# A change to a kernel

A Trainium2 kernel in raw Bass. Each change is traced through the code before it is run; then its result is given, and at the end why.

## The inputs

From the reference program:

~~~python
kernel_name = 'mk_flamingo_gated_d2_seqx_r8_c51c4e'
~~~

The reference program's inputs, by name, type and shape:

~~~text
x: float32 [8, 128, 512]
ctx_4096: float32 [8, 128, 512]
g_xattn: float32 [2]
g_ffn: float32 [2]
L0_xattn_Wq: float32 [512, 4096]
L0_xattn_Wk: float32 [512, 1024]
L0_xattn_Wv: float32 [512, 1024]
L0_xattn_Wo: float32 [4096, 512]
L0_xattn_q_norm_w: float32 [128]
L0_xattn_k_norm_w: float32 [128]
L0_ffn_A: float32 [8, 16, 512]
L0_ffn_B: float32 [8, 512, 16]
L0_ffn_Wr: float32 [8, 512]
L0_ffn_br: float32 [8]
L1_xattn_Wq: float32 [1536, 512]
L1_xattn_Wk: float32 [384, 512]
L1_xattn_Wv: float32 [384, 512]
L1_xattn_Wo: float32 [512, 1536]
L1_ffn_W_gate: float16 [1792, 512]
L1_ffn_W_up: float16 [1792, 512]
L1_ffn_W_down: float16 [512, 1792]
~~~

## The kernel

This version passes the check below. Parts that the changes do not touch are left out, as marked.

~~~python
from contextlib import ExitStack
import concourse.bass as bass
from concourse import mybir
F32 = mybir.dt.float32
F32R = mybir.dt.float32r
F16 = mybir.dt.float16
BF16 = mybir.dt.bfloat16
ALU = mybir.AluOpType
ACT = mybir.ActivationFunctionType
AX = mybir.AxisListType
P = 128
BATCH, SEQ, D = 8, 128, 512
KC = D // P
NT = BATCH
TOK = BATCH * SEQ
NH = 4
HALF = 4 * SEQ
KV = 2 * SEQ
VS = 4
# ... lines 20 to 22 left out
LW = P + EXPERTS
LORA_GAIN = EXPERTS * 2.0
FF = 1792
MT = FF // P
MD = 8
XS = 2.0 ** 11
# ... lines 29 to 44 left out
N = N0 + L1.groups * NT
GROUPS = L0.groups + L1.groups
def layer_of(n):
    return L0 if n < N0 else L1
def place(n):
    first = N0 - 2 * NT
    if first <= n < N0:
        return L0.groups - 2 + (n - first) % 2, (n - first) // 2
    return divmod(n, NT)
# ... lines 54 to 56 left out
    return 4 * g if g <= L0.groups else 4 * L0.groups + 3 * (g - L0.groups)
def projected(n):
    if n - 1 < N0:
# ... lines 60 to 65 stand in the diff
def beside(n):
    def tile(t):
        return t if 0 <= t < NT else None
    def second(m):
        return tile(m // 2) if m % 2 == 0 else None
    first = N0 - 2 * NT + 3
    return (tile(n + 4) if n + 4 >= 4 and n < 4 else None, second(n - first), second(n - first - 1),
            second(n - first - 2), tile(n - (N - NT) - 3))
# ... lines 74 to 81 left out
def making(kind, g):
# ... lines 83 to 94 left out
    if kind == "kv":
        return b - 14, b - 12, b - 11, (b - 10, b - 9)
    if kind == "q":
# ... lines 98 to 104 stand in the diff
        self.moments = sem("moments")
        self.vareps = sem("vareps")
        self.rstd = sem("rstd")
        self.xn = sem("xn")
        if k in (0, 3):
# ... lines 110 to 119 stand in the diff
            return ctx.enter_context(nc.sbuf_tensor(name, [P, n], dt))
        def sem(name):
            return ctx.enter_context(nc.semaphore(name))
        def chunks(ap, n):
            return ap.rearrange("p (k n) -> p k n", k=n)
        def pair(name, n):
            return tuple(sb(f"{name}_{which}", n, F16)[:, :] for which in ("hi", "lo"))
        NS = len(SETS)
        down_at = []
        def sb_at(name, n, dt=F32):
            down_at.append((nc.sbuf_base + 31) // 32 * 32)
            return sb(name, n, dt)
        xT_all = chunks(sb("xT", 2 * KC * TOK, F16)[:, :], 2 * KC)
        xT = xT_all[:, 0:KC, :], xT_all[:, KC:2 * KC, :]
        cT = tuple(chunks(w, KC) for w in pair("cT", KC * TOK))
        wq0 = sb("wq0", 2 * KC * NH * P, F16)
        wq1 = sb_at("wq1", 2 * KC * NH * P, F16)
        wkv0 = sb("wkv0", 2 * KC * 2 * P, F16)
        wkv1 = sb_at("wkv1", 2 * KC * 2 * P, F16)
# ... lines 139 to 145 stand in the diff
        craw = chunks(stage[:, 0:KC * TOK], KC)
        raw_lw = stage[:, KC * TOK:KC * TOK + KC * LW]
        raw_lb = stage[:, KC * TOK + KC * LW:KC * TOK + KC * LW + D]
        ff_in = nc.alloc_sbuf_tensor_at("ff_in", [P, 2 * KC * FF], F16, offset=stage_at)
        ff_w = [chunks(ff_in[:, i * KC * FF:(i + 1) * KC * FF], KC) for i in range(2)]
        w2 = nc.alloc_sbuf_tensor_at("w2", [P, 10 * KC * 2 * P], F16, offset=stage_at)
# ... lines 152 to 154 left out
        wo = [[w[:, i * NH * D:(i + 1) * NH * D] for i in range(2)] for w in (wo0, wo1, wo2)]
# ... lines 156 to 159 left out
        oT = [sb(f"oT{i}", 2 * NH * P, F16)[:, :].rearrange("p (w c q) -> p w c q", w=2, c=NH) for i in range(2)]
# ... lines 161 to 164 left out
        turned = sb("turned", 2 * 2 * NH * KV, F16)
# ... lines 166 to 174 left out
        xn = [sb(f"xn{i}", D)[:, :] for i in range(2)]
        xt = chunks(sb("x", NT * D)[:, :], NT)
# ... lines 177 to 179 left out
        hT = [tuple(sb(f"hT{i}_{w}", D, F32R)[:, :] for w in ("hi", "lo")) for i in range(2)]
        rows_at = [(nc.sbuf_base + 31) // 32 * 32 + i * 4 * D for i in range(2)]
        hidden = [sb(f"hidden{i}", D)[:, :] for i in range(2)]
# ... lines 183 to 212 left out
        es, ty = chunks(sb("es", 3 * NS)[:, :], 3), chunks(sb("ty", 3 * NS)[:, :], 3)
        ksum, kvar, kr = sb("ksum", 4), sb("kvar", 4), sb("kr", 4)
        qsum, qvar, rq = sb("qsum", 2 * NH), sb("qvar", 2 * NH), sb("rq", 4 * NH)
        mx, nb, sums, sums_in, rs = (sb(name, NH) for name in ("mx", "nb", "sums", "sums_in", "rs"))
        lg, lmx, lsum, lrs = sb("lg", 2 * EXPERTS), sb("lmx", 2), sb("lsum", 2), sb("lrs", 2)
        l_inv, tg_lora = sb("l_inv", 1), sb("tg_lora", 2)
# ... lines 219 to 240 stand in the diff
        in_norm_w, in_gates, in_bias, in_lora = sem("in_norm_w"), sem("in_gates"), sem("in_bias"), sem("in_lora")
        in_ff, in_down_first, in_down = sem("in_ff"), sem("in_down_first"), sem("in_down")
        consts, scalars, tanh_done = sem("consts"), sem("scalars"), sem("tanh_done")
# ... lines 244 to 253 left out
        wkv_hi, wkv_done = sem("wkv_hi"), sem("wkv_done")
        wo_hi, wo_done = sem("wo_hi"), sem("wo_done")
        lw_scaled, lw_done, tg_lora_done = sem("lw_scaled"), sem("lw_done"), sem("tg_lora_done")
        norm = [NormSems(lambda what, k=k: sem(f"norm{k}_{what}"), k) for k in range(4)]
        kv_done, q_done, s_done, pv_done, y_done = (sem(f"{n}_done") for n in ("kv", "q", "s", "pv", "y"))
        ksq_done, kvar_done, kr_done = sem("ksq_done"), sem("kvar_done"), sem("kr_done")
        vhi_done, vlo_done, kn_done = sem("vhi_done"), sem("vlo_done"), sem("kn_done")
        khi_done, klo_done, kturned = sem("khi_done"), sem("klo_done"), sem("kturned")
        qhi_done, qlo_done, qturned = sem("qhi_done"), sem("qlo_done"), sem("qturned")
        qsq_done, qvar_done, rq_done = sem("qsq_done"), sem("qvar_done"), sem("rq_done")
        mx_done, nb_done, exp_done, sc_done, rs_done = (
            sem(n) for n in ("mx_done", "nb_done", "exp_done", "sc_done", "rs_done"))
        phi_done, plo_done = sem("phi_done"), sem("plo_done")
        pturned = [sem(f"pturned{i}") for i in range(2)]
        ohi_done, olo_done, yadd_done = (sem(n) for n in ("ohi_done", "olo_done", "yadd_done"))
# ... lines 269 to 271 left out
        lora_rsum, lora_prob, lora_scaled, lora_turned = (
            sem(f"lora_{n}") for n in ("rsum", "prob", "scaled", "turned"))
        lora_hi, lora_lo, lora_out, lora_added = (sem(f"lora_{n}") for n in ("hi", "lo", "out", "added"))
        ff_gate, ff_sig, ff_up, ff_gated, ff_hidden = (
            sem(f"ff_{n}") for n in ("gate", "sig", "up", "gated", "hidden"))
        ff_hi, ff_lo, ff_down, ff_added = (sem(f"ff_{n}") for n in ("hi", "lo", "down", "added"))
        out_done = sem("out_done")
        def q_src(g):
            L = layer_of_group(g)
            w = a["wq_" + L.name].rearrange("(k p) n -> p k n", p=P)
            return w[:, :, bass.ds((g - L.first0) * L.qw, L.qw)]
        def kv_src(g):
            L = layer_of_group(g)
            w = a["wkv_" + L.name].rearrange("(k p) n -> p k n", p=P)
            return w[:, :, bass.ds((g - L.first0) * L.kvw, L.kvw)]
        def o_src(g):
            L = layer_of_group(g)
# ... lines 289 to 296 left out
        def kv_part(w, g, j):
            L = layer_of_group(g)
# ... lines 299 to 314 left out
        def _(sp):
# ... lines 316 to 318 left out
            def load_x(i, tiles):
                sp.dma_start(xt[:, tiles, :], x_src[:, tiles, :]).then_inc(in_x[i], 16)
            def load_context(i):
                cols = slice(SETS[i][0] * P, SETS[i][1] * P)
                sp.dma_start(craw[:, :, cols], ctx_src[:, :, cols]).then_inc(in_ctx[i], 16)
            def load_q(g):
                L = layer_of_group(g)
                sp.wait_ge(wq_done, KC * g)
                sp.dma_start(chunks(raw_q[:, 0:KC * L.qw], KC), q_src(g)).then_inc(in_q, 16)
            def load_kv(g):
                L = layer_of_group(g)
                sp.wait_ge(wkv_done, 2 * g)
                sp.dma_start(chunks(raw_kv[:, 0:KC * L.kvw], KC), kv_src(g)).then_inc(in_kv, 16)
            def load_o(g):
                L = layer_of_group(g)
                if g >= 1:
                    sp.wait_ge(wo_done, o_blocks(g))
                sp.dma_start(chunks(raw_o[:, 0:L.oc * D], L.oc), o_src(g)).then_inc(in_o, 16)
            def turn(n, i):
                sp.wait_ge(plo_done, NH * n + 2 * i + 2)
                if n >= 2:
                    sp.wait_ge(pv_done, n - 1)
                sp.dma_start_transpose(turned_in[:, n % 2, i], halves[:, i, :]).then_inc(pturned[i], 16)
            def turn_q(n):
                sp.wait_ge(qlo_done, n + 1)
                if n >= 2:
                    sp.wait_ge(s_done, 2 * (n - 1))
                sp.dma_start_transpose(q_half[n % 2], q_rows[:, :]).then_inc(qturned, 16)
            def turn_k(n):
                sp.wait_ge(klo_done, n + 1)
                if n >= 2:
                    sp.wait_ge(s_done, 2 * (n - 1))
# ... lines 351 to 357 stand in the diff
                for c in range(L1.oc):
                    sp.dma_start(o[L1.hd:P, :, c, :], o[rest * c:rest * (c + 1), :, L1.oc, :]).then_inc(omoved[n % 2], 16)
            def step(n):
                S, T = n + 1, n + 3
                norm0, norm1, lora, norm2, norm3 = beside(n)
                if n - 1 >= N0:
                    move_o(n - 1)
                if norm0 is not None:
                    turn_norm(0, norm0)
                if norm1 is not None:
                    turn_norm(1, norm1)
                if norm2 is not None:
                    turn_norm(2, norm2)
# ... lines 371 to 376 stand in the diff
                for kind, load in (("kv", load_kv), ("q", load_q), ("o", load_o)):
                    g = in_step(kind, 0, n)
                    if g is not None:
                        load(g)
                if 70 <= n < 70 + 2 * KC:
                    i, k = divmod(n - 70, KC)
                    sp.dma_start(ff_w[i][:, k, :], a[("gate_t", "up_t")[i]].rearrange("(k p) n -> p k n", p=P)[:, k, :]
                                 ).then_inc(in_ff, 16)
            load_x(0, slice(0, 2))
            sp.dma_start(chunks(raw_kv, KC), kv_src(0)).then_inc(in_kv, 16)
            load_context(0)
            for half, done in enumerate((in_q_first, in_q)):
                k = slice(2 * half, 2 * half + 2)
                sp.dma_start(chunks(raw_q, KC)[:, k, :], q_src(0)[:, k, :]).then_inc(done, 16)
            for w, name in ((q_weight, "q_norm_w"), (k_weight, "k_norm_w")):
                sp.dma_start(w, a[name].partition_broadcast(P)).then_inc(in_norm_w, 16)
            load_context(1)
            load_x(1, slice(2, 4))
            for i, name in enumerate(("g_xattn", "g_ffn")):
                sp.dma_start(gates[:, 2 * i:2 * i + 2], a[name].partition_broadcast(P)).then_inc(in_gates, 16)
# ... lines 397 to 405 left out
            turn(0, 0)
            turn(0, 1)
            turn_k(2)
            turn_q(2)
# ... lines 410 to 418 stand in the diff
                sp.wait_ge(ff_added, t + 1)
                sp.dma_start(out_dst[:, t, :], xt[:, t, :]).then_inc(out_done, 16)
            sp.wait_ge(out_done, 16 * (1 + NT - 4))
        @block.tensor
        def _(pe):
            def mm3(out, w, m, start=False, stop=False):
                pe.matmul(out, w[0], m[0], start=start, stop=False)
                pe.matmul(out, w[0], m[1], start=False, stop=False)
                return pe.matmul(out, w[1], m[0], start=False, stop=stop)
# ... lines 428 to 433 left out
                    pe.transpose(bank[4][:, 0:P], ident[:, :], ident[:, :])
            def norm_turn(k, t):
# ... lines 436 to 447 stand in the diff
                last.then_inc(norm[k].turned, 1)
            def kv_proj(n, sources=(0, 1), first=True, last=True):
                L, (g, t) = layer_of(n), place(n)
                if n >= 2 and first:
                    pe.wait_ge(kn_done, 2 * (n - 1) if n <= 4 else 2 * n)
                if t == 0 and first:
                    pe.wait_ge(wkv_done, 2 * g + 2)
                for i in sources:
                    if n < NT and i == 0:
# ... lines 457 to 462 left out
                    for k in range(KC):
                        done = mm3(out, tile_of((cT, xT)[i], k, t), cols(wkv[set_of_group(g)], kv_cols(g, k)), start=k == 0,
                                   stop=k == KC - 1)
                if last:
                    done.then_inc(kv_done, 1)
            def q_proj(n):
                L, (g, t) = layer_of(n), place(n)
                if n >= 2:
                    before = 1 if n == 2 else n
                    pe.wait_ge(qlo_done, before)
                    if before <= N0:
                        pe.wait_ge(qsq_done, NH * before)
# ... lines 475 to 478 left out
                for k in range(KC):
                    if t == 0:
                        pe.wait_ge(wq_done, KC * g + k + 1)
                    last = mm3(q_bank(n)[:, 0:L.qw], tile_of(xT, k, t), cols(wq[set_of_group(g)], q_cols(g, k)), start=k == 0,
                               stop=k == KC - 1)
                last.then_inc(q_done, 1)
            def scores(n):
                L = layer_of(n)
# ... lines 487 to 490 left out
                for h in range(NH):
                    q = [q_half[n % 2][0:L.hd, c * NH + h, :] for c in range(2)]
                    k = [k_half[n % 2][0:L.hd, 2 * c:2 * c + 2, :].rearrange("p s q -> p (s q)") for c in range(2)]
                    last = mm3(bank[h // 2][:, (h % 2) * KV:(h % 2 + 1) * KV], q, k, start=True, stop=True)
                    if h % 2:
                        last.then_inc(s_done, 1)
            def values(n):
                L = layer_of(n)
                for i in range(2):
                    pe.wait_ge(pturned[i], 16 * (n + 1))
                if n == 0:
                    pe.wait_ge(qlo_done, 2)
                    pe.wait_ge(qsq_done, 2 * NH)
                if n >= 1:
                    pe.wait_ge(olo_done, n)
                for kt in range(2):
                    last = mm3(bank[4][0:L.hd, :], [w[:, kt, 0:L.hd] for w in v[n % VS]],
                               [turned_out[:, n % 2, c, kt] for c in range(2)], start=kt == 0, stop=kt == 1)
                last.then_inc(pv_done, 1)
            def project(n):
                L, (g, t) = layer_of(n), place(n)
                pe.wait_ge(olo_done, n + 1)
                if L is L1:
# ... lines 514 to 525 stand in the diff
                for i in range(n):
                    last = pe.matmul(out, ones[:, :], ssq[:, first + i:first + i + 1], start=i == 0, stop=i == n - 1)
                return last
# ... lines 529 to 549 left out
            def lora_project(t):
                norm_ready(pe, 1, t)
                pe.wait_ge(lw_done, 3)
                for k in range(KC):
                    last = mm3(bank[2][:, 0:LW], tile_of(xT, k, t), [w[:, k * LW:(k + 1) * LW] for w in lw],
                               start=k == 0, stop=k == KC - 1)
                last.then_inc(lora_proj, 1)
# ... lines 557 to 559 left out
            def lora_project_out(t):
# ... lines 561 to 563 left out
                mm3(bank[3][:, :], tT[t % 2], lb, start=True, stop=True).then_inc(lora_out, 1)
            def step(n):
                S, T, Y = n + 1, n + 3, projected(n)
                norm0, norm1, lora, norm2, norm3 = beside(n)
# ... lines 568 to 571 left out
                    lora_project(lora)
                if S < N:
# ... lines 574 to 581 stand in the diff
                    lora_turn(lora)
                values(n)
                if lora is not None:
                    lora_project_out(lora)
            def gate_up(n):
                half, m = divmod(n, MT)
# ... lines 588 to 606 stand in the diff
                                             start=k == 0 and i == 0, stop=k == KC - 1 and i == 1)
                    last.then_inc(done, 1)
            def down(n):
                half, m = divmod(n, MT)
                if n == 0:
                    pe.wait_ge(in_down_first, 32)
                if n == 4:
                    pe.wait_ge(in_down, 80)
                for i, ready in enumerate((ff_hi, ff_lo)):
                    pe.wait_ge(ready, n + 1)
                    for t in range(4):
                        if m == 0 and i == 0 and half == 1:
# ... lines 619 to 626 stand in the diff
                            last.then_inc(ff_down, 1)
            pe.wait_ge(consts, 5)
            awake(22)
            norm_turn(0, 0)
            norm_turn(0, 1)
# ... lines 632 to 649 left out
            pe.wait_ge(norm[0].lo, 1)
# ... lines 651 to 654 left out
            norm_turn(0, 3)
            pe.wait_ge(ssq_o, 2)
            pe.wait_ge(nrm_ctx, 3)
            sum_squares(bank[2][:, SUMS + 3:SUMS + 4], 4, 2).then_inc(sum_o, 1)
            for n in range(N - 3):
# ... lines 660 to 685 stand in the diff
                down(n - 1)
            down(2 * MT - 1)
        @block.scalar
        def _(act):
            def copy(out, in_, scale=1.0):
                return act.activation(out, in_, ACT.Copy, scale=scale)
# ... lines 692 to 704 stand in the diff
                squares(cT[1][:, :, cols], craw[:, :, cols], ssq[:, C_SUM + i:C_SUM + i + 1]).then_inc(ssq_c, 1)
            def context_hi(t):
                i = set_of(t)
                act.wait_ge(cs_done, i + 1)
                copy(cT[0][:, :, t * P:(t + 1) * P], craw[:, :, t * P:(t + 1) * P], cs[:, i:i + 1]).then_inc(ctx_hi, 1)
# ... lines 710 to 752 left out
            def q_hi(n):
                L = layer_of(n)
# ... lines 755 to 757 left out
                copy(q_piece[:, 0, :, 0:L.hd], chunks(q_bank(n)[:, 0:L.qw], NH), QC).then_inc(qhi_done, 1)
# ... lines 759 to 767 left out
            def exps(n, i):
                act.wait_ge(nb_done, 2 * n + i + 1)
                for h in (2 * i, 2 * i + 1):
                    c, s = NH * (n % 4) + h, set_of(place(n)[1])
                    scale = rq[:, c:c + 1] if n < N0 else es[:, place(n)[0] % 3, s:s + 1]
# ... lines 773 to 781 left out
            def o_hi(n):
                L = layer_of(n)
                act.wait_ge(pv_done, n + 1)
                if n >= 2:
                    act.wait_ge(y_done, n - 1)
                copy(oT[n % 2][0:L.hd, 0], chunks(bank[4][0:L.hd, :], NH), 1.0 / PSCALE).then_inc(ohi_done, 1)
# ... lines 788 to 795 left out
            def weight_hi(kind, g, j):
                if kind == "q":
                    act.wait_ge(scale_q, g + 1)
                    sl = q_cols(g, j)
                    copy(wq[set_of_group(g)][0][:, sl], raw_q[:, sl], group_pair(s_q, g)[:, 0:1]).then_inc(wq_hi, 1)
# ... lines 801 to 804 left out
                else:
                    act.wait_ge(scale_o, g + 1)
                    sl = slice(j * D, (j + 1) * D)
                    copy(wo[set_of_group(g)][0][:, sl], raw_o[:, sl], group_pair(s_o, g)[:, 0:1]).then_inc(wo_hi, 1)
            def step(n):
                S, T = n + 1, n + 3
                norm0, norm1, lora, norm2, norm3 = beside(n)
# ... lines 812 to 834 left out
                if norm1 is not None:
                    norm_row_hi(1, norm1)
# ... lines 837 to 841 left out
                if T < N:
                    q_hi(T)
# ... lines 844 to 850 stand in the diff
                    lora_act_hi(lora)
                if S < N:
# ... lines 853 to 856 left out
            norm_hi(0, 0)
# ... lines 858 to 890 left out
            norm_hi(0, 3)
# ... lines 892 to 894 left out
                step(n)
            def sigmoid(n):
# ... lines 897 to 903 stand in the diff
                copy(hT[n % 2][0], hidden[n % 2]).then_inc(ff_hi, 1)
# ... lines 905 to 933 stand in the diff
        @block.vector
        def _(dve):
            def low(out, in_, hi):
                return dve.tensor_tensor(out, in_, hi, ALU.subtract)
            def scaled_low(out, in_, scale, hi):
                return dve.scalar_tensor_tensor(out, in_, scale, hi, ALU.mult, ALU.subtract)
            def norm_stats(k, t):
                if k == 0:
                    dve.wait_ge(in_x[0 if t < 2 else 1 if t < 4 else 2], 16)
                elif k == 1:
                    dve.wait_ge(yadd_done, N0 - 2 * NT + 2 * t + 2)
                elif k == 2:
                    dve.wait_ge(lora_added, t + 1)
                else:
                    dve.wait_ge(yadd_done, N - NT + t + 1)
                dve.bn_stats(stats[:, 6 * t:6 * t + 6], xt[:, t, :]).then_inc(norm[k].stats, 1)
                dve.wait_ge(norm[k].stats, t + 1)
                dve.bn_aggr(moments[:, 2 * t:2 * t + 2], stats[:, 6 * t:6 * t + 6]).then_inc(norm[k].moments, 1)
            def norm_scale(k, t):
                dve.wait_ge(norm[k].rstd, t + 1)
                if k in (1, 2) and t >= 1:
                    dve.wait_ge(norm[k].row_lo, rows_before(k, t))
# ... lines 956 to 967 stand in the diff
                dve.wait_ge(ctx_hi, t + 1)
                scaled_low(cT[1][:, :, sl], craw[:, :, sl], cs[:, set_of(t):set_of(t) + 1], cT[0][:, :, sl]).then_inc(ctx_lo, 1)
            def mean_square(out, total):
                return dve.tensor_scalar(out, total, TINY, NORM2, ALU.max, ALU.mult)
# ... lines 972 to 993 left out
            def alphas(i):
                c = slice(i, i + 1)
                dve.wait_ge(ics_done, i + 1)
                dve.tensor_scalar(alpha[:, 0, c], ics[:, c], XS * VC, VC, ALU.mult, ALU.min).then_inc(alpha_done, 1)
                dve.tensor_scalar(alpha[:, 1, c], cs[:, c], VC / XS, VC, ALU.mult, ALU.min).then_inc(alpha_done, 1)
# ... lines 999 to 1004 left out
            def k_rows_scaled(n):
# ... lines 1006 to 1010 left out
                for i in range(2):
                    out, rows = kn[:, i * L.hd:(i + 1) * L.hd], kv_bank(n)[:, i * L.kvw:i * L.kvw + L.hd]
                    if L is L0:
                        c = 2 * (n % 2) + i
                        dve.scalar_tensor_tensor(out, rows, kr[:, c:c + 1], k_weight, ALU.mult, ALU.mult
                                                 ).then_inc(kn_done, 1)
                    else:
                        dve.tensor_scalar(out, rows, alpha[:, i, s:s + 1], None, ALU.mult).then_inc(kn_done, 1)
            def q_low(n):
                L = layer_of(n)
# ... lines 1021 to 1023 left out
                scaled_low(q_piece[:, 1, :, 0:L.hd], chunks(q_bank(n)[:, 0:L.qw], NH), QC, q_piece[:, 0, :, 0:L.hd]
                           ).then_inc(qlo_done, 1)
            def row_max(n, i):
# ... lines 1027 to 1030 left out
                if n < N0:
                    c = NH * (n % 4) + 2 * i
                    dve.wait_ge(rq_done, n + 1)
                    dve.tensor_tensor(nb[:, pr], mx[:, pr], rq[:, c:c + 2], ALU.mult).then_inc(nb_done, 1)
                else:
                    g, s = place(n)[0], set_of(place(n)[1])
                    dve.wait_ge(es_done, g - L0.groups + 1)
                    dve.tensor_scalar(nb[:, pr], mx[:, pr], es[:, g % 3, s:s + 1], None, ALU.mult).then_inc(nb_done, 1)
            def rows_inverse(n):
                dve.wait_ge(exp_done, NH * n + NH)
                dve.tensor_scalar(sums_in[:, :], sums[:, :], 1.0 / PSCALE, None, ALU.mult).then_inc(sc_done, 1)
# ... lines 1042 to 1050 left out
            def o_low(n):
                L = layer_of(n)
                dve.wait_ge(ohi_done, n + 1)
                o = oT[n % 2][0:L.hd]
                scaled_low(o[:, 1], chunks(bank[4][0:L.hd, :], NH), 1.0 / PSCALE, o[:, 0]).then_inc(olo_done, 1)
            def y_add(n):
# ... lines 1057 to 1063 stand in the diff
                dve.wait_ge(lora_proj, t + 1)
                dve.wait_ge(in_bias, 16)
                dve.wait_ge(tg_lora_done, 3)
                dve.scalar_tensor_tensor(l8, bank[2][:, P:LW], l_inv[:, 0:1], bias_r[:, :], ALU.mult, ALU.add
# ... lines 1068 to 1070 left out
            def lora_scale(t):
# ... lines 1072 to 1075 left out
                dve.tensor_scalar(l8, l8, lrs[:, t % 2:t % 2 + 1], QC, ALU.mult, ALU.mult).then_inc(lora_prob, 1)
                dve.wait_ge(lora_prob, t + 1)
                dve.tensor_tensor(lora_act[t % 2].rearrange("p (h r) -> p h r", h=EXPERTS),
                                  bank[2][:, 0:P].rearrange("p (h r) -> p h r", h=EXPERTS),
                                  l8.rearrange("p (h r) -> p h r", r=1).to_broadcast([P, EXPERTS, RANK]),
                                  ALU.mult).then_inc(lora_scaled, 1)
# ... lines 1082 to 1084 left out
            def lora_add(t):
                dve.wait_ge(lora_out, t + 1)
                dve.scalar_tensor_tensor(xt[:, t, :], bank[3][:, :], tg_lora[:, 1:2], xt[:, t, :],
                                         ALU.mult, ALU.add).then_inc(lora_added, 1)
            def weight_low(kind, g, j):
# ... lines 1090 to 1094 left out
                elif kind == "kv":
                    dve.wait_ge(wkv_hi, 2 * g + j + 1)
                    scaled_low(kv_part(wkv[set_of_group(g)][1], g, j), kv_part(raw_kv, g, j), group_pair((s_k, s_v)[j], g)[:, 0:1],
                               kv_part(wkv[set_of_group(g)][0], g, j)).then_inc(wkv_done, 1)
# ... lines 1099 to 1103 left out
            def step(n):
                S, T, Y = n + 1, n + 3, projected(n)
                norm0, norm1, lora, norm2, norm3 = beside(n)
                next0, next1, _, _, next3 = beside(n + 1)
# ... lines 1108 to 1129 left out
                    v_low(T)
                    k_rows_scaled(T)
                if S < N:
# ... lines 1133 to 1154 stand in the diff
                if lora is not None:
                    lora_add(lora)
                    norm_stats(2, lora)
            norm_stats(0, 0)
            norm_stats(0, 1)
            norm_scale(0, 0)
            norm_scale(0, 1)
# ... lines 1162 to 1171 left out
            dve.tensor_tensor(k_weight, q_weight, k_weight, ALU.mult).then_inc(scalars, 1)
            dve.wait_ge(scalars, 1)
            dve.scalar_tensor_tensor(q_weight, k_weight, -1.0, k_weight, ALU.mult, ALU.max).then_inc(scalars, 1)
# ... lines 1175 to 1186 left out
            dve.tensor_scalar(k_weight, k_weight, w_max[:, 2:3], QSCALE, ALU.mult, ALU.mult).then_inc(scalars, 1)
# ... lines 1188 to 1216 left out
            norm_low(0, 3)
            q_low(2)
            norm_stats(0, 4)
            norm_scale(0, 4)
            dve.wait_ge(tanh_done, 1)
            dve.tensor_scalar(tg[:, 3:4], tg[:, 3:4], 1.0 / (XS * XS), None, ALU.mult).then_inc(scalars, 1)
            for n in range(N - 3):
# ... lines 1224 to 1235 stand in the diff
                low(hT[n % 2][1], hidden[n % 2], hT[n % 2][0].bitcast(F32)).then_inc(ff_lo, 1)
            def ff_add(t):
                dve.wait_ge(ff_down, t + 1)
                dve.wait_ge(scalars, 8)
# ... lines 1240 to 1292 stand in the diff
                hidden_lo(n)
                if n == MT:
                    for t in range(4):
                        ff_add(t)
            for t in range(4, NT):
                ff_add(t)
        @block.gpsimd
        def _(pool):
            def power(out, in_, half):
                return pool.tensor_tensor(out, in_, half, ALU.pow)
            def norm_rstd(k, t):
                pool.wait_ge(norm[k].moments, t + 1)
                pool.tensor_scalar(var_e[:, t:t + 1], moments[:, 2 * t + 1:2 * t + 2], LN_EPS, XS ** -2, ALU.add, ALU.mult
                                   ).then_inc(norm[k].vareps, 1)
# ... lines 1307 to 1316 stand in the diff
                pool.tensor_tensor(rows[:, D:2 * D], xn[xn_slot(k, t)], rows[:, 0:D], ALU.subtract
                                   ).then_inc(norm[k].row_lo, 1)
            def k_norm(n):
                g, t = place(n)
                c, e = slice(2 * (n % 2), 2 * (n % 2) + 2), 2 * set_of(t)
                pool.wait_ge(ksq_done, 2 * n + 2)
                pool.wait_ge(ek_done, set_of(t) + 1 if g == 0 else g + NS)
# ... lines 1324 to 1326 left out
            def k_pieces(n):
                L = layer_of(n)
                pool.wait_ge(kn_done, 2 * n + 2)
                if n >= 1:
                    pool.wait_ge(kturned, 16 * n)
                rows = chunks(kn[:, 0:2 * L.hd], 2)
                pool.tensor_copy(k_piece[:, 0, :, 0:L.hd], rows).then_inc(khi_done, 1)
# ... lines 1334 to 1348 left out
            def k_eps(g, first, last):
                s = group_pair(s_k, g)[:, 0:1]
                cols = slice(2 * first, 2 * last)
                pool.tensor_scalar(ek[:, g % 3, cols], kb[:, cols], s, s, ALU.mult, ALU.mult).then_inc(ek_done, 1)
# ... lines 1353 to 1380 left out
            def split(raw, out, s, scaled, count, done):
                hi, lo = out
# ... lines 1383 to 1386 left out
            def context_scale(i):
# ... lines 1388 to 1392 left out
                pool.tensor_tensor(cs2[:, c], cs[:, c], cs[:, c], ALU.mult).then_inc(cs2_done, 1)
# ... lines 1394 to 1398 left out
            def output_factors():
                pool.wait_ge(ics_done, NS)
                pool.tensor_scalar(iu[:, :], ics[:, :], 1.0 / VC, 1.0 / (VC * XS), ALU.mult, ALU.max).then_inc(iu_done, 1)
# ... lines 1402 to 1408 left out
            def lora_scales():
# ... lines 1410 to 1414 left out
                pool.tensor_scalar(l_inv[:, :], s_r[:, 1:2], 1.0 / XS, None, ALU.mult).then_inc(tg_lora_done, 1)
# ... lines 1416 to 1421 left out
            def step(n):
                S, T = n + 1, n + 3
                norm0, norm1, lora, norm2, norm3 = beside(n)
# ... lines 1425 to 1435 left out
                if norm2 is not None:
                    norm_rows(2, norm2)
                if T < N0:
                    k_norm(T)
                for kind, scale in (("kv", kv_scale), ("q", q_scale), ("o", o_scale)):
                    g = in_step(kind, 2, n)
                    if g is not None:
                        scale(g)
                if n == 21:
# ... lines 1445 to 1450 stand in the diff
                if n == 23:
                    split(raw_lb, lb, s_b[:, 0:1], lw_scaled, 3, lw_done)
# ... lines 1453 to 1455 left out
                if n == 85:
                    pool.wait_ge(q_done, N - NT)
                    pool.wait_ge(kv_done, N - NT)
# ... lines 1459 to 1475 left out
            pool.memset(kb[:, :], XS * XS * RMS_EPS * L0.hd).then_inc(consts, 1)
# ... lines 1477 to 1490 left out
            norm_rstd(0, 3)
# ... lines 1492 to 1495 left out
            o_scale(0)
            q_norm(2)
# ... lines 1498 to 1505 stand in the diff
    from concourse import mybir as _mybir
    from concourse.bass_utils import run_bass_kernel_spmd as _run
    i = {k: _np.asarray(v) for k, v in inputs.items()}
    def by_group(L, wk, wv):
        k, v = (w.reshape(D, L.groups, L.hd) for w in (wk, wv))
        return _np.concatenate([k, v], axis=2).reshape(D, L.groups * L.kvw)
    wo_heads = i["L1_xattn_Wo"].T.reshape(L1.groups, NH, L1.hd, D)
    laid = {
        "x": i["x"].reshape(TOK, D),
# ... lines 1515 to 1537 left out
~~~

## The check

Each version is built for the chip and then run in the instruction-level simulator with its race detector on. The run must end, and the outputs must be finite and agree with the reference within bounds. A version can fail by a data race, a semaphore race, a deadlock, NaN or inf, wrong values, a read of memory that it has not written, or a refusal by the build. The simulator fills memory that was never written with NaN and refuses most reads of bytes that still belong to an earlier tile.

## Change 1, to the kernel above

~~~diff
--- before.py
+++ after.py
@@ -60,6 +60,7 @@
         return n - 1 if n >= 1 else None
     return n - 2 if n - 2 >= N0 else None
 ROWS0 = 4
+TURNED3 = 3
 SETS = ((0, 1), (1, 3), (3, NT))
 def set_of(t):
     return 0 if t < 1 else 1 if t < 3 else 2
@@ -98,7 +99,7 @@
         return b - 11, b - 9, b - 8, (b - 7, b - 6, b - 5, b - 4)
     return b - 8, b - 6, b - 5, (b - 4, b - 3, b - 2, b - 1)[:layer_of_group(g).oc]
 def turned_by_dma(k, t):
-    return k in (1, 2) or k == 0 and t >= ROWS0
+    return k in (1, 2) or k == 0 and t >= ROWS0 or k == 3 and t != TURNED3
 class NormSems:
     def __init__(self, sem, k):
         self.stats = sem("stats")
@@ -110,10 +111,9 @@
             self.turned = sem("turned")
             self.hi = sem("hi")
             self.lo = sem("lo")
-        if k < 3:
-            self.row_hi = sem("row_hi")
-            self.row_lo = sem("row_lo")
-            self.moved = sem("moved")
+        self.row_hi = sem("row_hi")
+        self.row_lo = sem("row_lo")
+        self.moved = sem("moved")
 def build(nc, a):
     with ExitStack() as ctx:
         def sb(name, n, dt=F32):
@@ -139,7 +139,9 @@
         wo0, wo1 = sb("wo0", 2 * NH * D, F16), sb("wo1", 2 * NH * D, F16)
         raw_q_all = sb_at("raw_q", KC * NH * P)
         raw_q = raw_q_all[:, :]
+        raw_kv_at = (nc.sbuf_base + 31) // 32 * 32
         raw_kv = sb("raw_kv", KC * 2 * P)[:, :]
+        rows3 = [nc.alloc_sbuf_tensor_at(f"rows3_{i}", [P, 2 * D], F16, offset=raw_kv_at + i * 4 * D)[:, :] for i in range(2)]
         raw_o = sb("raw_o", NH * D)[:, :]
         stage_at = (nc.sbuf_base + 31) // 32 * 32
         stage = sb("stage", KC * FF)
@@ -219,22 +221,34 @@
         bank = [ctx.enter_context(nc.psum_tensor(f"bank{i}", [P, 512], F32)) for i in range(8)]
         SUMS = 3 * P
         def norm_bank(k, t):
-            return bank[2 if k == 0 and t == 0 else 4 if k == 3 and t >= NT - 2 else 3]
+            return bank[2 if k == 0 and t == 0 else 3]
         def kv_bank(n):
             return bank[5 if n in (1, 3) else 7]
         def q_bank(n):
             return bank[4 if n == 1 else 6]
         def xn_slot(k, t):
             return k - 1 if k in (1, 2) else t % 2
-        def rows_slot(k):
+        def y_bank(n):
+            return bank[7 if n == N - 5 else 5]
+        def gate_bank(n):
+            return bank[(6, 2, 6)[n] if n < 3 else 4 + n % 2]
+        def up_bank(n):
+            return bank[(7, 3, 7)[n] if n < 3 else 6 + n % 2]
+        def rows_slot(k, t):
+            if k == 3:
+                return rows3[rows_before(k, t) % 2]
             return n_rows[1 if k == 2 else 0]
+        def rows_slots(k):
+            return 2 if k == 3 else 1
         def rows_before(k, t):
-            return t - ROWS0 if k == 0 else t
+            return t - ROWS0 if k == 0 else t - 1 if k == 3 and t > TURNED3 else t
+        def turned_before(k, t):
+            return t - TURNED3 if k == 3 else t
         def norm_ready(engine, k, t):
             if turned_by_dma(k, t):
                 engine.wait_ge(norm[k].moved, 16 * (rows_before(k, t) + 1))
             else:
-                engine.wait_ge(norm[k].lo, t + 1)
+                engine.wait_ge(norm[k].lo, turned_before(k, t) + 1)
         in_x = [sem(f"in_x{i}") for i in range(3)]
         in_q_first, in_q, in_kv, in_o = sem("in_q_first"), sem("in_q"), sem("in_kv"), sem("in_o")
         in_ctx = [sem(f"in_ctx{i}") for i in range(NS)]
@@ -351,7 +365,9 @@
                 sp.dma_start_transpose(k_half[n % 2], k_rows[:, :]).then_inc(kturned, 16)
             def turn_norm(k, t):
                 sp.wait_ge(norm[k].row_lo, rows_before(k, t) + 1)
-                sp.dma_start_transpose(xT_all[:, :, t * P:(t + 1) * P], rows_slot(k)).then_inc(norm[k].moved, 16)
+                if k == 3 and t >= 1:
+                    sp.wait_ge(norm[3].moved, 16 * rows_before(k, t))
+                sp.dma_start_transpose(xT_all[:, :, t * P:(t + 1) * P], rows_slot(k, t)).then_inc(norm[k].moved, 16)
             def move_o(n):
                 sp.wait_ge(olo_done, n + 1)
                 o, rest = oT[n % 2], P - L1.hd
@@ -371,6 +387,8 @@
                 if T < N:
                     turn_k(T)
                     turn_q(T)
+                if norm3 is not None:
+                    turn_norm(3, norm3)
                 if S < N:
                     turn(S, 0)
                     turn(S, 1)
@@ -410,9 +428,20 @@
             sp.dma_start(bias_r[:, :], a["lora_bias"].partition_broadcast(P)).then_inc(in_bias, 16)
             sp.dma_start(chunks(raw_lw, KC), a["lora_w"].rearrange("(k p) n -> p k n", p=P)).then_inc(in_lora, 16)
             sp.dma_start(raw_lb, a["lora_b"]).then_inc(in_lora, 16)
-            for n in range(N):
+            for n in range(N - 3):
                 step(n)
+            move_o(N - 4)
+            turn_norm(3, 2)
+            turn(N - 2, 0)
+            turn(N - 2, 1)
+            move_o(N - 3)
+            turn(N - 1, 0)
+            turn(N - 1, 1)
+            move_o(N - 2)
+            turn_norm(3, 4)
             move_o(N - 1)
+            for t in range(5, NT):
+                turn_norm(3, t)
             sp.wait_ge(ff_added, 4)
             sp.dma_start(out_dst[:, 0:4, :], xt[:, 0:4, :]).then_inc(out_done, 16)
             for t in range(4, NT):
@@ -436,12 +465,6 @@
                 pe.wait_ge(norm[k].xn, t + 1)
                 if k == 0 and t >= 3:
                     pe.wait_ge(norm[0].lo, t)
-                if k == 3 and 1 <= t < NT - 2:
-                    pe.wait_ge(norm[3].lo, t)
-                if k == 3 and t == NT - 2:
-                    pe.wait_ge(olo_done, N)
-                if k == 3 and t == NT - 1:
-                    pe.wait_ge(norm[3].lo, t)
                 for c in range(KC):
                     last = pe.transpose(norm_bank(k, t)[:, c * P:(c + 1) * P], xn[xn_slot(k, t)][:, c * P:(c + 1) * P],
                                         ident[:, :])
@@ -514,12 +537,16 @@
                     pe.wait_ge(omoved[n % 2], 16 * L1.oc * ((n - N0) // 2 + 1))
                 if n == 0:
                     pe.wait_ge(kn_done, 8)
-                if n >= 1:
+                if n == N - 5:
+                    pe.wait_ge(kn_done, 2 * N)
+                elif n == N - 4:
+                    pe.wait_ge(yadd_done, n - 1)
+                elif n >= 1:
                     pe.wait_ge(yadd_done, n)
                 for c in range(L.oc):
                     if t == 0:
                         pe.wait_ge(wo_done, o_blocks(g) + c + 1)
-                    last = mm3(bank[5][:, :], [oT[n % 2][:, w, c, :] for w in range(2)],
+                    last = mm3(y_bank(n)[:, :], [oT[n % 2][:, w, c, :] for w in range(2)],
                                [w[:, c * D:(c + 1) * D] for w in wo[set_of_group(g)]], start=c == 0, stop=c == L.oc - 1)
                 last.then_inc(y_done, 1)
             def sum_squares(out, first, n):
@@ -574,8 +601,6 @@
                     scores(S)
                 if T < N:
                     q_proj(T)
-                if norm3 is not None:
-                    norm_turn(3, norm3)
                 if Y is not None:
                     project(Y)
                 if lora is not None:
@@ -588,19 +613,21 @@
                 toks = slice(half * HALF, (half + 1) * HALF)
                 if n == 0:
                     pe.wait_ge(in_ff, 32 * KC)
-                    pe.wait_ge(norm[3].lo, 4)
-                if n < 3:
-                    if n > 0:
-                        pe.wait_ge(ff_hidden, n)
-                    banks = bank[6], bank[7]
-                else:
+                    pe.wait_ge(qlo_done, N)
+                    pe.wait_ge(yadd_done, N - 4)
+                    for t in range(2, 4):
+                        norm_ready(pe, 3, t)
+                if n == 2:
+                    pe.wait_ge(ff_hidden, 1)
+                if n >= 3:
                     pe.wait_ge(ff_hidden, max(n - 1, 3))
-                    banks = bank[4 + n % 2], bank[6 + n % 2]
                 if n == 3:
                     pe.wait_ge(yadd_done, N)
                 if n == 4:
-                    pe.wait_ge(norm[3].lo, NT)
-                for w, out, done in zip(ff_w, banks, (ff_gate, ff_up)):
+                    pe.wait_ge(olo_done, N)
+                if n == MT:
+                    norm_ready(pe, 3, NT - 1)
+                for w, out, done in zip(ff_w, (gate_bank(n), up_bank(n)), (ff_gate, ff_up)):
                     for k in range(KC):
                         for i in range(2):
                             last = pe.matmul(out[:, :], w[:, k, m * P:(m + 1) * P], xT[i][:, k, toks],
@@ -619,8 +646,8 @@
                             pe.wait_ge(ff_added, t + 1)
                         if n == 0 and i == 0 and t == 0:
                             pe.wait_ge(exp_done, NH * N)
-                        if n == 0 and i == 0 and t == 3:
-                            pe.wait_ge(norm[3].lo, NT - 2)
+                        if n == 0 and i == 0 and t == 2:
+                            pe.wait_ge(ff_hidden, 2)
                         last = pe.matmul(bank[t][:, :], hT[n % 2][i][:, t * P:(t + 1) * P], down_w(m),
                                          start=m == 0 and i == 0, stop=m == MT - 1 and i == 1)
                         if m == MT - 1 and i == 1:
@@ -660,26 +687,21 @@
                 step(n)
             scores(N - 2)
             project(N - 5)
-            norm_turn(3, 2)
             values(N - 3)
             scores(N - 1)
             project(N - 4)
             norm_turn(3, 3)
             gate_up(0)
             values(N - 2)
-            norm_turn(3, 4)
+            gate_up(1)
             project(N - 3)
-            gate_up(1)
             values(N - 1)
-            norm_turn(3, 5)
-            project(N - 2)
             down(0)
             gate_up(2)
+            project(N - 2)
+            down(1)
             project(N - 1)
-            norm_turn(3, 6)
-            down(1)
             gate_up(3)
-            norm_turn(3, 7)
             down(2)
             for n in range(4, 2 * MT):
                 gate_up(n)
@@ -692,13 +714,16 @@
             def squares(out, in_, total, scale=1.0):
                 return act.activation(out, in_, ACT.Square, scale=scale, accum_out=total)
             def norm_hi(k, t):
-                act.wait_ge(norm[k].turned, t + 1)
+                act.wait_ge(norm[k].turned, turned_before(k, t) + 1)
                 copy(xT[0][:, :, t * P:(t + 1) * P], chunks(norm_bank(k, t)[:, :], KC)).then_inc(norm[k].hi, 1)
             def norm_row_hi(k, t):
                 act.wait_ge(norm[k].xn, t + 1)
-                if t >= 1:
-                    act.wait_ge(norm[k].moved, 16 * t)
-                copy(rows_slot(k)[:, 0:D], xn[xn_slot(k, t)]).then_inc(norm[k].row_hi, 1)
+                older = rows_before(k, t) + 1 - rows_slots(k)
+                if older >= 1:
+                    act.wait_ge(norm[k].moved, 16 * older)
+                if k == 3 and t == 0:
+                    act.wait_ge(wkv_done, 2 * GROUPS)
+                copy(rows_slot(k, t)[:, 0:D], xn[xn_slot(k, t)]).then_inc(norm[k].row_hi, 1)
             def square_context(i):
                 cols = slice(SETS[i][0] * P, SETS[i][1] * P)
                 act.wait_ge(in_ctx[i], 16)
@@ -844,7 +869,7 @@
                 if T < N0:
                     q_squares(T)
                 if norm3 is not None:
-                    norm_hi(3, norm3)
+                    norm_row_hi(3, norm3)
                 if S < N:
                     probs_high(S, 0)
                 if lora is not None:
@@ -897,7 +922,7 @@
                 act.wait_ge(ff_gate, n + 1)
                 if n >= 2:
                     act.wait_ge(ff_lo, n - 1)
-                act.activation(hidden[n % 2], bank[6 if n < 3 else 4 + n % 2][:, :], ACT.Sigmoid, scale=1.0 / XS
+                act.activation(hidden[n % 2], gate_bank(n)[:, :], ACT.Sigmoid, scale=1.0 / XS
                                ).then_inc(ff_sig, 1)
             def hidden_hi(n):
                 act.wait_ge(ff_hidden, n + 1)
@@ -905,29 +930,29 @@
             o_hi(N - 4)
             exps(N - 2, 0)
             exps(N - 2, 1)
-            norm_hi(3, 2)
+            norm_row_hi(3, 2)
             probs_high(N - 2, 0)
             probs_high(N - 2, 1)
+            o_hi(N - 3)
             norm_hi(3, 3)
-            o_hi(N - 3)
             exps(N - 1, 0)
             exps(N - 1, 1)
             probs_high(N - 1, 0)
             probs_high(N - 1, 1)
+            norm_row_hi(3, 4)
             sigmoid(0)
             hidden_hi(0)
             o_hi(N - 2)
-            norm_hi(3, 4)
             sigmoid(1)
             hidden_hi(1)
             o_hi(N - 1)
-            norm_hi(3, 5)
+            norm_row_hi(3, 5)
             sigmoid(2)
             hidden_hi(2)
-            norm_hi(3, 6)
+            norm_row_hi(3, 6)
             sigmoid(3)
             hidden_hi(3)
-            norm_hi(3, 7)
+            norm_row_hi(3, 7)
             for n in range(4, 2 * MT):
                 sigmoid(n)
                 hidden_hi(n)
@@ -956,12 +981,12 @@
                 if k in (0, 3) and t >= 2 and turned_by_dma(k, t - 2):
                     dve.wait_ge(norm[k].row_lo, rows_before(k, t - 2) + 1)
                 if k in (0, 3) and t >= 2 and not turned_by_dma(k, t - 2):
-                    dve.wait_ge(norm[k].turned, t - 1)
+                    dve.wait_ge(norm[k].turned, turned_before(k, t - 2) + 1)
                 dve.tensor_scalar(xn[xn_slot(k, t)], xt[:, t, :], moments[:, 2 * t:2 * t + 1], rstd[:, t:t + 1],
                                   ALU.subtract, ALU.mult).then_inc(norm[k].xn, 1)
             def norm_low(k, t):
                 sl = slice(t * P, (t + 1) * P)
-                dve.wait_ge(norm[k].hi, t + 1)
+                dve.wait_ge(norm[k].hi, turned_before(k, t) + 1)
                 low(xT[1][:, :, sl], chunks(norm_bank(k, t)[:, :], KC), xT[0][:, :, sl]).then_inc(norm[k].lo, 1)
             def context_low(t):
                 sl = slice(t * P, (t + 1) * P)
@@ -1057,7 +1082,7 @@
                 g, t = place(n)
                 dve.wait_ge(y_done, n + 1)
                 dve.wait_ge(ty_done, g + 1)
-                dve.scalar_tensor_tensor(xt[:, t, :], bank[5][:, :], ty[:, g % 3, set_of(t):set_of(t) + 1], xt[:, t, :],
+                dve.scalar_tensor_tensor(xt[:, t, :], y_bank(n)[:, :], ty[:, g % 3, set_of(t):set_of(t) + 1], xt[:, t, :],
                                          ALU.mult, ALU.add).then_inc(yadd_done, 1)
             def router_logits(t):
                 l8 = lg[:, (t % 2) * EXPERTS:(t % 2 + 1) * EXPERTS]
@@ -1133,22 +1158,20 @@
                     rows_inverse(S)
                 if T < N:
                     q_low(T)
-                if norm3 is not None:
-                    norm_low(3, norm3)
                 if S < N:
                     probs_low(S, 0)
                 if lora is not None:
                     lora_low(lora)
                 if S < N:
                     probs_low(S, 1)
-                if Y is not None:
+                if Y is not None and n < N - 4:
                     y_add(Y)
                 if next0 is not None:
                     norm_stats(0, next0)
                     norm_scale(0, next0)
                 if next1 is not None:
                     norm_stats(1, next1)
-                if next3 is not None:
+                if next3 is not None and n < N - 4:
                     norm_stats(3, next3)
                 for chunk in weight_chunks(n):
                     weight_low(*chunk)
@@ -1224,12 +1247,12 @@
                 step(n)
             def gated(n):
                 dve.wait_ge(ff_sig, n + 1)
-                dve.tensor_tensor(hidden[n % 2], bank[6 if n < 3 else 4 + n % 2][:, :], hidden[n % 2], ALU.mult
+                dve.tensor_tensor(hidden[n % 2], gate_bank(n)[:, :], hidden[n % 2], ALU.mult
                                   ).then_inc(ff_gated, 1)
             def hide(n):
                 dve.wait_ge(ff_gated, n + 1)
                 dve.wait_ge(ff_up, n + 1)
-                dve.tensor_tensor(hidden[n % 2], bank[7 if n < 3 else 6 + n % 2][:, :], hidden[n % 2], ALU.mult
+                dve.tensor_tensor(hidden[n % 2], up_bank(n)[:, :], hidden[n % 2], ALU.mult
                                   ).then_inc(ff_hidden, 1)
             def hidden_lo(n):
                 dve.wait_ge(ff_hi, n + 1)
@@ -1240,53 +1263,50 @@
                 dve.scalar_tensor_tensor(xt[:, t, :], bank[t % 4][:, :], tg[:, 3:4], xt[:, t, :], ALU.mult, ALU.add
                                          ).then_inc(ff_added, 1)
             o_low(N - 4)
-            norm_scale(3, 2)
             row_max(N - 2, 0)
             row_max(N - 2, 1)
+            y_add(N - 6)
+            norm_stats(3, 2)
             y_add(N - 5)
             norm_stats(3, 3)
-            norm_low(3, 2)
             rows_inverse(N - 2)
+            norm_scale(3, 2)
             norm_scale(3, 3)
             probs_low(N - 2, 0)
             probs_low(N - 2, 1)
-            norm_low(3, 3)
             o_low(N - 3)
             row_max(N - 1, 0)
+            norm_low(3, 3)
             row_max(N - 1, 1)
             y_add(N - 4)
             norm_stats(3, 4)
             rows_inverse(N - 1)
-            norm_scale(3, 4)
             probs_low(N - 1, 0)
             probs_low(N - 1, 1)
+            norm_scale(3, 4)
             gated(0)
             hide(0)
             o_low(N - 2)
-            norm_low(3, 4)
             hidden_lo(0)
             y_add(N - 3)
             norm_stats(3, 5)
             gated(1)
             hide(1)
+            o_low(N - 1)
+            hidden_lo(1)
             norm_scale(3, 5)
-            hidden_lo(1)
-            o_low(N - 1)
-            norm_low(3, 5)
             y_add(N - 2)
             norm_stats(3, 6)
             gated(2)
             hide(2)
+            hidden_lo(2)
             norm_scale(3, 6)
-            hidden_lo(2)
             y_add(N - 1)
             norm_stats(3, 7)
-            norm_low(3, 6)
-            norm_scale(3, 7)
             gated(3)
             hide(3)
             hidden_lo(3)
-            norm_low(3, 7)
+            norm_scale(3, 7)
             for n in range(4, 2 * MT):
                 gated(n)
                 hide(n)
@@ -1307,10 +1327,10 @@
                 pool.wait_ge(norm[k].vareps, t + 1)
                 power(rstd[:, t:t + 1], var_e[:, t:t + 1], half_neg[:, 0:1]).then_inc(norm[k].rstd, 1)
             def norm_rows(k, t):
-                rows, before = rows_slot(k), rows_before(k, t)
+                rows, before = rows_slot(k, t), rows_before(k, t)
                 pool.wait_ge(norm[k].xn, t + 1)
-                if before >= 1:
-                    pool.wait_ge(norm[k].moved, 16 * before)
+                if before + 1 - rows_slots(k) >= 1:
+                    pool.wait_ge(norm[k].moved, 16 * (before + 1 - rows_slots(k)))
                 if k == 0:
                     pool.tensor_copy(rows[:, 0:D], xn[xn_slot(k, t)]).then_inc(norm[k].row_hi, 1)
                 pool.wait_ge(norm[k].row_hi, before + 1)
@@ -1445,6 +1465,8 @@
                     lora_scales()
                 if T < N:
                     k_pieces(T)
+                if norm3 is not None:
+                    norm_rows(3, norm3)
                 if n == 22:
                     for j, s in enumerate((s_l, s_r)):
                         split(lora_part(raw_lw, j), [lora_part(w, j) for w in lw], s[:, 0:1], lw_scaled, j + 1, lw_done)
@@ -1498,8 +1520,12 @@
             norm_rstd(0, 4)
             for n in range(N - 3):
                 step(n)
-            for t in range(2, NT):
+            norm_rstd(3, 2)
+            norm_rstd(3, 3)
+            norm_rows(3, 2)
+            for t in range(4, NT):
                 norm_rstd(3, t)
+                norm_rows(3, t)
 def kernel(**inputs):
     import numpy as _np
     import concourse.bacc as _bacc
~~~

### Trace

1. The hunks in diff order.
 - `TURNED3 = 3`; `turned_by_dma` now covers k=3 except tile 3.
 - `NormSems`: `row_hi`, `row_lo`, `moved` exist for every k.
 - `rows3`: two F16 tiles placed over `raw_kv`.
 - Helpers: `norm_bank`, `y_bank`, `gate_bank`, `up_bank`, `rows_slot(k, t)`, `rows_slots`, `rows_before`, `turned_before`, `norm_ready`.
 - SP: `turn_norm` serialises k=3; `norm3` joins `step`; the tail is written out.
 - PE: k=3 waits leave `norm_turn`; `project` gets new waits and `y_bank`; `norm_turn` leaves `step`; `gate_up` and `down` change waits and banks; the tail is reordered.
 - ACT: `norm_hi` count, `norm_row_hi` waits, `gate_bank`, tail.
 - DVE: `norm_scale`, `norm_low`, `y_add` bank, guards `n < N - 4`, gate and up banks, tail.
 - Pool: `norm_rows` for k=3 in `step` and tail.

2. Sizes. `n == 85` waits `q_done, N - NT`, and T is 88 there, which fits N=96; that value is used below, with N-relative names also checked. `norm3` is `tile(n - 91)`: tiles 0 and 1 at steps 91 and 92, and the loop ends at 92. Tiles 2 to 7 belong to the tails. `y_add(90)` and `norm_stats(3, 2)`, guarded out at n=92, reappear in the DVE tail, each once.

3. Space for `rows3`. `raw_kv` is 1024 F32, 4096 bytes. Each `rows3` tile is 1024 F16, 2048 bytes, at offsets 0 and 2048. It fits exactly, and the start is a multiple of 32.

4. Does `rows3` overwrite live `raw_kv`? The first writer is ACT `norm_row_hi(3, 0)`, behind `act.wait_ge(wkv_done, 2 * GROUPS)`. `weight_low` increments `wkv_done` once per (g, j), after `wkv_hi`, so the full count means both readers finished with every group. Tile 1 follows in ACT order, and pool writes only after `row_hi`. The down-weight placement lines are left out; the printed `sb_at` calls name `wq1`, `wkv1` and `raw_q`, not `raw_kv`. Closed on the printed lines.

5. Slot reuse. `rows_before(3, t)` gives 0, 1, 2 for tiles 0, 1, 2 and 3, 4, 5, 6 for tiles 4 to 7; the slots alternate 0,1,0,1,0,1,0. Writers wait for `moved` of 16 times (before - 1): tile 2 waits 16, tile 4 waits 32, tile 7 waits 80. Could mixed DMA increments satisfy these early? `sp.wait_ge(norm[3].moved, 16 * rows_before(k, t))` leaves only one k=3 transpose in flight, so each full 16 is unambiguous, as the Trainium skill's DMA page demands for a shared semaphore. All printed transposes are issued from SP, one stream.

6. `xn` reuse, slot t%2. Tile 2 waits `row_lo` 1, tile 3 waits 2, tile 4 waits 3, tile 5 waits `turned` 1 (tile 3 on PE), tile 6 waits `row_lo` 4, tile 7 waits 5. Pool waits for `row_hi` before its subtraction, so `row_lo` covers the ACT reader too. Every count matches its producer.

7. `xT` overwritten while projections read it? Tile t's transpose follows `row_lo`, then `xn`, stats, and `yadd_done` of 88+t+1. That add needs `project(88+t)`, which PE issues after the last `q_proj(88+t)` of that tile. PE matmuls complete in program order on the Trainium skill's PSUM page, so the readers have finished.

8. Bank 7 for `project(91)`. Its previous reader is the kv path. `kn_done` 192 follows `k_rows_scaled(95)`, itself after `v_low(95)` on DVE. `project(92)` uses bank 5, last read by `y_add(90)`: `yadd_done` 91. `project(93)` waits 93, so `y_add(92)` has released bank 5.

9. Gate banks. `gate_up(0)` writes 6 and 7: `qlo_done` 96 frees 6, `yadd_done` 92 means `y_add(91)` has left 7. `gate_up(1)` writes 2 and 3: bank 3's last readers are `norm_hi(3, 3)` and `norm_low(3, 3)`, closed by `norm[3].lo` 1 through `norm_ready`; the printed bank 2 readers are the lora ones, which precede on DVE. `gate_up(2)` waits `ff_hidden` 1. `gate_up(3)` writes 5 and 7 with `ff_hidden` 3 and `yadd_done` 96. `gate_up(4)` writes 4 and 6 with `olo_done` 96 and `ff_hidden` 3.

10. `down(0)` writes banks 0 and 1 after `exp_done` 384, then 2 and 3 after `ff_hidden` 2, which is `hide(1)`, behind `sigmoid(1)` and `gated(1)`. No collision remains on 2 or 3. For `hT`, `gate_up(2)` follows `down(0)` and `gate_up(3)` follows `down(1)`, so `hidden_hi` waits on `ff_hidden` that postdates the older read.

11. Token readiness. `gate_up(0)` reads tiles 0 to 3: `moved` 48 covers 0, 1, 2 and `lo` 1 covers 3. `gate_up(14)` reads tiles 4 to 7: `moved` 112 is all seven transposes.

12. Deadlock, first half of the tail. SP at step 92 sits in `turn_norm(3, 1)` before `turn(93, ...)`; it needs pool after `k_pieces(95)` and ACT after `q_hi(95)`, neither needing `turn(93)`. The printed position of the old `norm_low(3, norm3)` puts its scale ahead of `probs_low`. Then pool `norm_rstd(3, 3)` needs `project(91)`, which needs `move_o(91)`, already issued. `scale(3, 2)` feeds ACT `norm_row_hi(3, 2)` before `probs_high(94)`, and DVE runs that scale before `probs_low(94)`. `norm_turn(3, 3)` follows `project(92)`, which needs `move_o(92)`, the first SP tail item. ACT `norm_hi(3, 3)` then precedes `exps(95)`, while `row_max(95, 0)` and `norm_low(3, 3)` do not need those exps. No cycle.

13. Second half. `gate_up(0)` needs transpose 2, before `turn(94, ...)` on SP. `hide(0)` then frees `o_low(94)` for `move_o(94)`; `values(95)` needs `olo_done` 95, met. `down(0)` needs `hide(1)`, behind `y_add(93)`, whose `project(93)` precedes `down(0)`. `project(94)` needs `move_o(94)`. `project(95)` needs `move_o(95)`, behind `turn_norm(3, 4)`, whose rows come from `stats 4` after `y_add(92)`. DVE `norm_scale(3, 6)` before `y_add(95)` needs `norm_rstd(3, 6)` after pool `norm_rows(3, 5)`; ACT issues `norm_row_hi(3, 5)` before `sigmoid(2)`, with `moved` 48 already reached. `gate_up(3)` needs `yadd_done` 96, reachable. The tail drains.

14. SP's shortened loop: steps 93 to 95 formerly issued `move_o` 92 to 94 and turns of 94 and 95; the new tail lists them all. Three further semaphores are allocated, for k=3.

15. Forecast. Every suspicion closed. The riskiest new access is `rows3` over `raw_kv`, closed by `act.wait_ge(wkv_done, 2 * GROUPS)`; next is `gate_up(1)` in banks 2 and 3, closed by `norm[3].lo` and, before `down(0)`, `ff_hidden` 2. What remains is unseen code around bank 2 and the step order. A pass is expected.

Verdict before the run: it passes the check (chance of passing: 84 in 100).

### Result

The version passed the check.

## Why change 1 passed

A near version failed with a data race:

~~~text
RaceCondition: Single-core race (core 0)
WRITE(hT0_hi) without proper synchronization with prior op READ(hT0_hi) which is PE instruction #6524, but this WRITE is only synchronized with PE instructions through #6523.
Prior Instruction I-9338 :  PE Matmult wait:S[exp_done]>=384 out=[dt.float32@bank0_set:[[512, 128], [1, 512]]] in=[dt.float32r@down_first_set:[[2048, 128], [1, 512]], dt.float32r@hT0_hi_set:[[512, 128], [1, 128]]] start_tensor_calc=True stop_tensor_calc=False tile_size=(128, 128) tile_position=(0, 0) 
[cut]
~~~

From that version to this one:

~~~diff
--- before.py
+++ after.py
@@ -366,4 +366,6 @@
             def turn_norm(k, t):
                 sp.wait_ge(norm[k].row_lo, rows_before(k, t) + 1)
+                if k == 3 and t >= 1:
+                    sp.wait_ge(norm[3].moved, 16 * rows_before(k, t))
                 sp.dma_start_transpose(xT_all[:, :, t * P:(t + 1) * P], rows_slot(k, t)).then_inc(norm[k].moved, 16)
             def move_o(n):
@@ -695,7 +697,7 @@
             project(N - 3)
             values(N - 1)
+            down(0)
             gate_up(2)
             project(N - 2)
-            down(0)
             down(1)
             project(N - 1)
~~~

The easiest place to break is the two-slot `hT`. `down(0)` reads `hT[0]`, and `hidden_hi(2)` writes `hT[0]` again through `copy(hT[n % 2][0], hidden[n % 2])`. ACT waits there only for `ff_hidden` 3. `hide(2)` gives that count after `ff_up` 3, which `gate_up(2)` raises on PE. No semaphore reports `down(0)` itself, so its issue place on PE is the guard: with `down(0)` ahead of `gate_up(2)`, the count 3 follows its reads, since matmuls complete in program order (Trainium skill, PSUM page).

The near version issued `gate_up(2)`, `project(N - 2)`, then `down(0)`. Its message shows a write of `hT0_hi` against a Matmult into bank0 that waits `exp_done` 384 (4 × 96). That is the first matmul of `down(0)`; the writer is likely `hidden_hi(2)`. "Only through #6523" fits the last matmul of `project(N - 2)`, which `y_add(N - 2)`, ahead of `gated(2)` on DVE, brings into the chain (likely). Rule: from the code and the message.

The other differing line, `sp.wait_ge(norm[3].moved, 16 * rows_before(k, t))`, keeps one k=3 transpose in flight, so a partial count cannot mix two DMAs. Its omission alone: not run.

On a chip. No chip run of this version is shown, and a pass in the simulator leaves that open.

The trace in hindsight. The forecast was right. Step 10 decided it: `down(0)` precedes `gate_up(2)`, and `down(1)` precedes `gate_up(3)`, which orders each `hT` rewrite after the older read.

Step 9 is false in "the printed bank 2 readers are the lora ones": `norm_bank(0, 0)` is bank 2 as well, so `norm_hi(0, 0)` and `norm_low(0, 0)` read it, long before `gate_up(1)`.

Left-out lines or guesses: step 2 inferred N=96, which `exp_done` 384 confirms; step 4 on the down-weight placement; step 12 on where `norm_scale(3, norm3)` stands in the DVE step; step 14 on "Three further semaphores", whose total was not formed. The pass settles these doubts for the simulator and the build only.

To carry over. When a tail of matmuls is reordered, take each double-buffered operand and find the semaphore count that lets its slot be rewritten; the PE instruction that this count waits for, here through `ff_up` and DVE, must be the last matmul that reads the slot or come after it.
